# A change to a kernel

A Trainium2 kernel in raw Bass. Each change is traced through the code before it is run; then its result is given, and at the end why.

## The inputs

From the reference program:

~~~python
kernel_name = 'mk_seq_postln_d1_jaxref_r4_4be0c8'
_drawn_inputs = setup_inputs
def setup_inputs(seed: int=0):
    np.random.seed(seed)
    _w = jnp.asarray
    def _L0_attn_setup():
        import jax, jax.numpy as jnp
        import numpy as np
        D_MODEL = 256
        NHEAD = 16
        WIN = 128
        key = jax.random.key(seed)
        k0, k1, k2 = jax.random.split(key, 3)
        B, S = (4, 1024)
        x = jax.random.normal(k0, (B, S, D_MODEL), dtype=jnp.float32)
        Wqkv = jax.random.normal(k1, (D_MODEL, 3 * D_MODEL), dtype=jnp.float32) * 0.02
        bqkv = jnp.zeros((3 * D_MODEL,), dtype=jnp.float32)
        Wout = jax.random.normal(k2, (D_MODEL, D_MODEL), dtype=jnp.float32) * 0.02
        bout = jnp.zeros((D_MODEL,), dtype=jnp.float32)
        return {'x': x, 'Wqkv': Wqkv, 'bqkv': bqkv, 'Wout': Wout, 'bout': bout}
    _L0_attn_in = _L0_attn_setup()
    def _L0_ffn_setup():
        import jax, jax.numpy as jnp
        import numpy as np
        EPS = 1e-05
        def _quantize(W):
            gamma = jnp.mean(jnp.abs(W))
            return jnp.clip(jnp.round(W / (gamma + EPS)), -1.0, 1.0)
        key = jax.random.key(seed)
        k_x, k_w1, k_b1, k_w2, k_b2 = jax.random.split(key, 5)
        n_embd = 256
        d_ff = 4 * n_embd
        B, S = (4, 1024)
        bound1 = 1.0 / np.sqrt(n_embd)
        bound2 = 1.0 / np.sqrt(d_ff)
        x = jax.random.normal(k_x, (B, S, n_embd), dtype=jnp.float32)
        W1 = jax.random.uniform(k_w1, (d_ff, n_embd), jnp.float32, -bound1, bound1)
        b1 = jax.random.uniform(k_b1, (d_ff,), jnp.float32, -bound1, bound1)
        W2 = jax.random.uniform(k_w2, (n_embd, d_ff), jnp.float32, -bound2, bound2)
        b2 = jax.random.uniform(k_b2, (n_embd,), jnp.float32, -bound2, bound2)
        return {'x': x, 'W1': W1, 'b1': b1, 'W2': W2, 'b2': b2}
    _L0_ffn_in = _L0_ffn_setup()
    _d = {'L0_attn_x': _L0_attn_in['x'], 'L0_attn_Wqkv': _L0_attn_in['Wqkv'], 'L0_attn_bqkv': _L0_attn_in['bqkv'], 'L0_attn_Wout': _L0_attn_in['Wout'], 'L0_attn_bout': _L0_attn_in['bout'], 'L0_ffn_W1': _L0_ffn_in['W1'], 'L0_ffn_b1': _L0_ffn_in['b1'], 'L0_ffn_W2': _L0_ffn_in['W2'], 'L0_ffn_b2': _L0_ffn_in['b2']}
    _x0 = _d['L0_attn_x']
    _d['L0_attn_x'] = jax.random.normal(jax.random.fold_in(jax.random.key(seed), 1), (16, 512, 256), dtype=_x0.dtype)
    del _x0
    return _d
def setup_inputs(seed=0):
    import zlib
    import numpy as np
    out = dict(_drawn_inputs(seed))
    spreads = {'L0_attn_bqkv': (0.0, 0.1), 'L0_attn_bout': (0.0, 0.1)}
    factors = {'L0_attn_Wqkv': 8.0, 'L0_ffn_b1': 21.92, 'L0_ffn_b2': 64.0}
    for name, (base, spread) in spreads.items():
        noise = np.random.default_rng([zlib.crc32(name.encode()), seed]).standard_normal(out[name].shape)
        drawn = base * np.exp(spread * noise) if base else spread * noise
        out[name] = jnp.asarray(drawn.astype(out[name].dtype))
    for name, factor in factors.items():
        out[name] = (out[name] * factor).astype(out[name].dtype)
    return out
~~~

## The kernel

This version passes the check below. Parts that the changes do not touch are left out, as marked.

~~~python
from contextlib import ExitStack
import concourse.bass as bass
from concourse import mybir
F32 = mybir.dt.float32
F32R = mybir.dt.float32r
ALU = mybir.AluOpType
ACT = mybir.ActivationFunctionType
P = 128
B, S, D = 16, 512, 256
H, DH, W = 16, 16, 128
FF = 1024
NB = S // W
KC = D // P
FC = FF // P
QUADS = H // 4
TB = S // P
# ... lines 17 to 45 stand in the diff
def banks():
    out, n = {}, 0
    for v in range(QUADS):
        for step in SIDE[v]:
            if name_of(step) in USES_BANK:
                out[(v, step)] = n % N_SHARED
# ... lines 52 to 58 stand in the diff
        total = sum(COST.get(name_of(s), (0, 0))[0] for s in SIDE[v])
        units = [((i + SCORES_AT[0]) / UNITS * total * SCORES_AT[1], "scores", i) for i in range(UNITS)]
        units += [((i + MAXIMA_AT[0]) / UNITS * total * MAXIMA_AT[1], "max", i) for i in range(UNITS)]
        units.sort()
        at, slot = 0, []
        for s in SIDE[v]:
            cost, places = COST.get(name_of(s), (0, 0))
            slot.append([(int((pos - at) / cost * places), kind, i)
                         for pos, kind, i in units if cost and at <= pos < at + cost])
            at += cost
        out.append(slot)
# ... lines 70 to 75 stand in the diff
    return 0 <= at < B, 1 <= at <= B, 0 <= at + 1 < B, 0 <= at + 2 < B
def row_of(v, step, at):
    attn, post, nxt, nxt2 = stages(at)
    name = name_of(step)
    if name in POST:
        return (-1, None) if post else None
    if name in ("qk", "vp"):
        return (1, None) if nxt else None
# ... lines 84 to 89 stand in the diff
            return (0, v + 1) if attn else None
        return (1, 0) if nxt else None
    if v == 0:
        return (-1, 3) if post else None
    return (0, v - 1) if attn else None
def max_quad(v, at):
    attn, _, nxt, _ = stages(at)
    if v < 2:
        return (0, v + 2) if attn else None
    return (1, v - 2) if nxt else None
def dve_order(v):
    out, late, maxima = [], [], 0
# ... lines 102 to 104 left out
    for step, woven in zip(SIDE[v], WOVEN[v]):
        while late and (any(name_of(s) == NEEDS.get(name_of(step)) for _, s in late)
                        or name_of(step) in USES_BANK and len(late) >= N_SHARED):
            out.append(("side", late.pop(0)[1]))
        for _, kind, i in woven:
            if kind == "max":
# ... lines 111 to 117 stand in the diff
    return out
def steps(step):
    for row in range(-2, B + 1):
        step(row, row)
def postln_layer(nc, xT, x, wqkv, bqk, bv, wout, bout, w1T, b1, w2T, b2, out):
    ctx = ExitStack()
    with ctx:
        def sb(name, shape, dt=F32):
            return ctx.enter_context(nc.sbuf_tensor(name, shape, dt))
        def sem(name):
            return ctx.enter_context(nc.semaphore(name))
        WQKV = [sb("wqkv_hi", [P, KC, 3 * D], F32R), sb("wqkv_lo", [P, KC, 3 * D], F32R)]
# ... lines 130 to 136 stand in the diff
        BOUT = sb("bout_rep", [P, D])
        B2 = sb("b2_rep", [P, D])
        IDN = sb("identity", [P, P])
# ... lines 140 to 144 left out
        SQ = sb("q_stack", [P, 8, S], F32R)
        SK = [sb("k_stack_top", [P, 8, S], F32R), sb("k_stack_bottom", [P, 8, S], F32R)]
        VN = sb("v_next", [P, TB, D])
# ... lines 148 to 155 stand in the diff
        X1 = sb("x1", [P, TB, D])
        HID = [sb("hid_hi", [P, FC, S // 2], F32R), sb("hid_lo", [P, FC, S // 2], F32R)]
        RMAX = sb("rmax", [P, 4, NB])
        NMW = sb("neg_max", [P, 72])
        NM = NMW[:, 0:8 * NB].rearrange("p (a g n) -> p a g n", a=2, g=4)
        NMT = sb("neg_maxT", [8 * NB, W], F32R)
        ST = sb("ln_stats", [P, TB, 6])
        MV1 = sb("ln1_mv", [P, TB, 2])
        MV2 = sb("ln2_mv", [P, TB, 2])
        VE = sb("var_eps", [P, TB])
        HALF = sb("minus_half", [P, TB])
        RS1 = sb("ln1_rstd", [P, TB])
        NEG1 = sb("ln1_neg_mean", [P, TB])
        NMR1 = sb("ln1_neg_mean_rstd", [P, TB])
# ... lines 170 to 174 left out
        PST = [bank("st_a"), bank("st_b")]
        PMX = [bank(f"mx{i}") for i in range(N_MAX)]
        PG = [bank(f"shared{n}") for n in range(N_SHARED)]
        FLAT = "p c n -> p (c n)"
        PRF = PR[:, 1].rearrange("p g w -> p (g w)")
# ... lines 180 to 189 stand in the diff
        s_w1 = sem("w1_in")
# ... lines 191 to 193 left out
        s_const = sem("constants")
        s_blank = sem("blank_constants")
# ... lines 196 to 202 stand in the diff
        s_wsplit_h = sem("weights_hi")
        s_wsplit_l = sem("weights_lo")
# ... lines 205 to 216 left out
        s_mxr = sem("max_read")
        s_nmh = sem("neg_max_hi")
        s_nm = sem("neg_max_done")
        s_nmtf = sem("neg_maxT_full")
        s_nmt = sem("neg_maxT_done")
        s_nmin = [sem(f"neg_max_in{v}") for v in range(4)]
        s_stf = sem("scores_full")
        s_exp = sem("exp_done")
# ... lines 225 to 234 stand in the diff
        s_xrb = sem("x_residual_biased")
        s_opf = sem("out_proj_full")
        s_y = sem("y_done")
        s_st1 = sem("ln1_stats_done")
# ... lines 239 to 251 stand in the diff
        s_z = sem("z_done")
        s_st2 = sem("ln2_stats_done")
# ... lines 254 to 260 stand in the diff
            sp.dma_start(WQRAW, wqkv.rearrange("(c p) n -> p c n", p=P)).then_inc(s_wq, 16)
            sp.dma_start(BQK[:, :], bqk).then_inc(s_small, 16)
            sp.dma_start(BV[:, :], bv).then_inc(s_small, 16)
            def more_weights():
                for k in range(2):
                    sp.dma_start(W1RAW[k], w1T[P * k:P * k + P]).then_inc(s_w1, 16)
# ... lines 267 to 273 stand in the diff
                c, ih = v // 2, v % 2
                sp.wait_ge(s_qkh, 4 * r + 2 * c + 2)
                sp.wait_ge(s_qkl, 4 * r + 2 * c + 2)
                if first and v == 0:
                    sp.wait_ge(s_ones, 32)
                if not first:
                    sp.wait_ge(s_stf, 12 * (4 * r - 4 + v) + 12)
                if not (first and v < 2):
                    sp.wait_ge(s_mxf, 12 * (4 * r + v - 2) + 12)
# ... lines 283 to 288 left out
            def step(b, at):
                attn, post, nxt, nxt2 = stages(at)
                if nxt2:
                    if at != -2:
                        sp.wait_ge(s_xl, b + 2)
                    sp.dma_start(XRAW[:, :, :], xT[b + 2:b + 3].rearrange("a (c p) t -> p (a c) t", p=P)) \
                        .then_inc(s_x, 16)
                if at == -2:
                    more_weights()
                    sp.wait_ge(s_const, CONSTANTS)
# ... lines 299 to 308 stand in the diff
                    if v > 0 and nxt:
                        stack(b + 1, v - 1, at == -1)
# ... lines 311 to 320 stand in the diff
                    if q is not None:
                        r, vq = b + q[0], q[1]
                        sp.wait_ge(s_nmt, 4 * r + vq + 1)
                        if at is None or 4 * (at + q[0]) + vq > 1:
                            sp.wait_ge(s_stf, 12 * (4 * r + vq - 1))
# ... lines 326 to 339 stand in the diff
            pe.wait_ge(s_wsplit_h, 1)
            pe.wait_ge(s_wsplit_l, 1)
            def weight_totals():
                pe.wait_ge(s_abs, 3)
                pe.matmul(PMX[0][:, 0:2], ONES, ABS[:, 0:2], start=True, stop=False)
                pe.matmul(PMX[0][:, 0:1], ONES, ABS[:, 2:3], start=False, stop=True).then_inc(s_gam, 1)
                pe.wait_ge(s_thr, 1)
            reader = [None] * N_SHARED
# ... lines 348 to 352 left out
            def scores(b, v, i, at):
# ... lines 354 to 362 left out
                for m in BLOCKS[u]:
                    _, _, q0, n = PCOL[m]
                    col = n * (m == 0)
                    mm = pe.matmul(PST[i % 2][:, col:col + n], SK[c][:, hd, W * m:W * m + W],
                                   SQ[:, hd, q0:q0 + n], start=True, stop=True)
                mm.then_inc(s_stf, 1)
            def max_scores(r, v, i, first):
                g, u = i // 3, i % 3
                c, hd = v // 2, 4 * (v % 2) + g
                rows = slice(0, 112)
                if i == 0:
# ... lines 374 to 389 stand in the diff
                name = name_of(step)
                r = b + dr
                first = at is not None and at + dr == 0
                G, n = None, BANK.get((v, step))
                if n is not None:
                    G = PG[n] if name == "pvb" else bank_free(n, b)
                if name == "pva" or name == "pvb":
# ... lines 397 to 400 left out
                    for m in ((0, 1) if name == "pva" else (2, 3)):
                        col, pitch, q0, width = PCOL[m]
                        for g in range(4):
                            lo = col + pitch * (g % 2)
                            mm = pe.matmul(G[32 * g:32 * g + 32, q0:q0 + width], VAUG[:, vq, m, g, :],
                                           PR[:, vq % 2, g // 2, lo:lo + width], start=(m == 0), stop=(m == 3),
                                           skip_group_check=True)
# ... lines 408 to 425 stand in the diff
                        pe.wait_ge(s_xh, 2 * r + 2)
                        pe.wait_ge(s_xl, r + 1)
                    cols = slice(P * j, P * j + P)
# ... lines 429 to 431 left out
                elif name == "vp":
                    i = step[1]
                    for t in (2 * i, 2 * i + 1):
                        mm = split3(G[:, D * (t % 2):D * (t % 2) + D],
                                    lambda a, kc: XT[a][:, kc, P * t:P * t + P],
# ... lines 437 to 498 stand in the diff
                                               W2Q[:, f, :], start=(f == 0 and a == 0),
                                               stop=(f == FC - 1 and a == 1))
                    mm.then_inc(s_f2f, 1)
                    reader[n] = (s_z, 2, hf + 1, dr)
            def step(b, at):
                attn = stages(at)[0]
# ... lines 505 to 519 left out
                        def passed():
                            units(places[0] + 1)
# ... lines 522 to 531 left out
        def _(act):
            act.wait_ge(s_wq, 16)
            act.activation(WQKV[0][:, :, :], WQRAW, ACT.Identity).then_inc(s_wsplit_h, 1)
            def weight_sums(i):
# ... lines 536 to 540 left out
                else:
                    act.wait_ge(s_w2, 16)
# ... lines 543 to 559 stand in the diff
                act.wait_ge(s_stf, 12 * q + i + 1)
                act.activation(PR[:, v % 2, g // 2, lo:lo + n], PST[i % 2][:, 0:n], ACT.Exp, scale=SCALE) \
                    .then_inc(s_exp, 1)
            def side_work(v, step, b, dr, vq, at):
                name = name_of(step)
                r = b + dr
                first = at is not None and at + dr == 0
                n = BANK.get((v, step))
                G = PG[n] if n is not None else None
# ... lines 569 to 585 left out
                elif name == "vp":
# ... lines 587 to 590 left out
                    act.activation(VN[:, 2 * i:2 * i + 2, :].rearrange("p t d -> p (t d)"), G[:, :],
                                   ACT.Identity).then_inc(s_v, 1)
                elif name == "nmt":
                    q = 4 * r + vq
# ... lines 595 to 622 stand in the diff
                    act.wait_ge(s_opf, 2 * r + 2)
                    act.activation(X1T[0][:, i, :], G[:, :], ACT.Identity).then_inc(s_x1h, 1)
# ... lines 625 to 634 stand in the diff
                    if at == -1 and v == 0:
                        weight_sums(0)
                    for k, (step, woven) in enumerate(zip(SIDE[v], WOVEN[v])):
# ... lines 638 to 648 stand in the diff
        def _(dve):
            dve.memset(VAUG[:, :, :, :, :], 1.0).then_inc(s_const, 1)
            dve.memset(NMW[:, :], 0.0).then_inc(s_const, 1)
            dve.memset(SQ[:, :, :].bitcast(F32), 1.0).then_inc(s_const, 1)
            dve.wait_ge(s_wsplit_h, 1)
# ... lines 654 to 664 stand in the diff
                    .then_inc(s_dconst, 1)
                dve.wait_ge(s_dconst, 1)
                dve.tensor_scalar(THR[:, 2:4], THR[:, 0:2], -0.5, None, ALU.mult).then_inc(s_dconst, 1)
                dve.wait_ge(s_dconst, 2)
                dve.tensor_scalar(THR[:, 0:2], THR[:, 0:2], 0.5, None, ALU.mult).then_inc(s_thr, 1)
# ... lines 670 to 701 left out
            def side_work(v, step, b, dr, vq, at):
# ... lines 703 to 706 left out
                G = PG[n] if n is not None else None
                if step == ("xs", 1) and first:
                    dve.wait_ge(s_xh, 2)
                    dve.tensor_tensor(XT[1][:, :, :], XRAW[:, :, :], XT[0][:, :, :].bitcast(F32),
                                      ALU.subtract).then_inc(s_xl, 1)
                elif name == "qk":
                    j = step[1]
                    dve.wait_ge(s_qkh, 4 * r + j + 1)
# ... lines 715 to 738 stand in the diff
                    i = step[1]
# ... lines 740 to 742 left out
                    dve.tensor_tensor(y, G[:, :].rearrange("p (t d) -> p t d", t=2), y, ALU.add) \
                        .then_inc(s_y, 1)
# ... lines 745 to 764 stand in the diff
                    dve.tensor_tensor(X1T[1][:, i, :], G[:, :], X1T[0][:, i, :].bitcast(F32), ALU.subtract) \
                        .then_inc(s_x1l, 1)
                elif name == "f1":
# ... lines 768 to 775 stand in the diff
                    dve.wait_ge(s_x1b, r + 1)
                    z = X1[:, 2 * hf:2 * hf + 2, :]
                    dve.tensor_tensor(z, G[:, :].rearrange("p (t d) -> p t d", t=2), z, ALU.add) \
                        .then_inc(s_z, 1)
                elif name == "ln2":
                    t, hf = step[1], step[1] // 2
                    dve.wait_ge(s_mv1, 4 * r + 4)
# ... lines 783 to 816 left out
        def _(pool):
# ... lines 818 to 820 left out
            pool.affine_select(out=IDN[:, :], in_=IDN[:, :], compare_op=ALU.not_equal, fill=1.0, base=0,
                               pattern=[[-1, P]], channel_multiplier=1).then_inc(s_const, 1)
            pool.affine_select(out=BAND[:, 0:W], in_=BAND[:, 0:W], compare_op=ALU.is_ge, fill=MASKED, base=0,
                               pattern=[[1, W]], channel_multiplier=-1).then_inc(s_const, 1)
            pool.affine_select(out=BAND[:, 2 * W:3 * W], in_=BAND[:, 2 * W:3 * W], compare_op=ALU.is_ge,
                               fill=MASKED, base=0, pattern=[[-1, W]], channel_multiplier=1) \
# ... lines 827 to 833 stand in the diff
            def mask(b, v, g):
# ... lines 835 to 841 left out
                for pr_after, n in ((inner[:, :, 2 * W:3 * W], 4), (outer[:, :, 3 * W:4 * W], 2)):
                    last = pool.affine_select(out=pr_after, in_=pr_after, compare_op=ALU.is_ge, fill=0.0, base=0,
                                              pattern=[[0, n], [-1, W]], channel_multiplier=1)
                last.then_inc(s_mask, 1)
            def v_in_place(r, v, first):
# ... lines 847 to 853 stand in the diff
                name = name_of(step)
                r = b + dr
                first = at is not None and at + dr == 0
                if step == ("xs", 1) and not first:
                    pool.wait_ge(s_xh, 2 * r + 2)
                    pool.tensor_tensor(XT[1][:, :, :], XRAW[:, :, :], XT[0][:, :, :].bitcast(F32),
                                       ALU.subtract).then_inc(s_xl, 1)
                elif name == "xr":
                    pool.wait_ge(s_xr, 16 * r + 16)
                    if first:
# ... lines 864 to 878 stand in the diff
                                       ALU.add).then_inc(s_x1b, 1)
                elif name == "ln2" and step[1] % 2 == 1:
                    hf = step[1] // 2
# ... lines 882 to 888 stand in the diff
                    pool.wait_ge(s_rs2, 2 * r + hf + 1)
                    for t in (2 * hf, 2 * hf + 1):
                        pool.tensor_scalar(X1[:, t, :], X1[:, t, :], MV2[:, t, 0:1], RS2[:, t:t + 1],
                                           ALU.subtract, ALU.mult).then_inc(s_o, 1)
            def step(b, at):
                attn = stages(at)[0]
# ... lines 895 to 938 left out
~~~

## The check

Each version is built for the chip and then run in the instruction-level simulator with its race detector on. The run must end, and the outputs must be finite and agree with the reference within bounds. A version can fail by a data race, a semaphore race, a deadlock, NaN or inf, wrong values, a read of memory that it has not written, or a refusal by the build. The simulator fills memory that was never written with NaN and refuses most reads of bytes that still belong to an earlier tile.

## Change 1, to the kernel above

~~~diff
--- before.py
+++ after.py
@@ -17,29 +17,28 @@
 EPS = 1e-5
 SCALE = 1.0 / 16.0
 MASKED = -1e30
-CONSTANTS = 11
+CONSTANTS = 10
 PCOL = {1: (0, 384, 0, 384), 2: (768, 384, 128, 384), 3: (1536, 512, 256, 256), 0: (1792, 512, 0, 256)}
 PW = 2560
 SIDE = [
-    [("qk", 0), "nmt", "pva", "pvb", ("vp", 0), "ut", ("vp", 1), ("ot", 0), ("ot", 1), ("qk", 1), ("op", 0),
-     ("op", 1)],
-    [("ln1", 0), ("ln1", 1), ("ln1", 2), ("qk", 2), "nmt", ("ln1", 3), "pva", "pvb", ("x1", 0), ("x1", 1),
-     ("x1", 2), ("x1", 3), "ut", ("x1t", 0), ("x1t", 1), ("qk", 3), ("f1", 0, 0)],
-    [("f1", 0, 1), ("xs", 0), "nmt", ("f1", 0, 2), ("xs", 1), ("f1", 0, 3), "pva", "pvb", ("f2", 0), "ut",
-     ("f1", 1, 0)],
-    [("f1", 1, 1), "nmt", "xr", ("ln2", 0), ("ln2", 1), ("f1", 1, 2), ("f1", 1, 3), "pva", "pvb",
-     ("f2", 1), "ut", ("ln2", 2), ("ln2", 3)],
+    [("qk", 0), "nmt", "pva", "pvb", ("vp", 0), ("ot", 0), ("qk", 1), ("vp", 1), ("od", 1), ("ot", 1), ("op", 0),
+     ("ln1", 0), ("ln1", 1), ("op", 1)],
+    [("ln1", 2), ("ln1", 3), ("qk", 2), "nmt", "pva", "pvb", ("x1", 0), ("x1", 1), ("x1", 2), ("x1", 3), ("qk", 3),
+     ("x1t", 0), ("x1t", 1), ("f1", 0, 0)],
+    [("f1", 0, 1), ("xs", 0), "nmt", ("f1", 0, 2), ("xs", 1), ("f1", 0, 3), "pva", "pvb", ("f2", 0), ("f1", 1, 0)],
+    [("od", 0), ("f1", 1, 1), "nmt", "xr", ("ln2", 0), ("ln2", 1), ("f1", 1, 2), ("f1", 1, 3), "pva", "pvb",
+     ("f2", 1), ("ln2", 2), ("ln2", 3)],
 ]
-COST = {"qk": (3072, 6), "vp": (3072, 12), "op": (3072, 12), "ut": (1024, 4), "ot": (1024, 4), "x1t": (1024, 4),
-        "nmt": (256, 1), "f1": (2560, 10), "f2": (8192, 32), "pva": (2200, 1), "pvb": (2200, 1)}
+COST = {"qk": (3072, 6), "vp": (3072, 12), "op": (3072, 12), "x1t": (1024, 4),
+        "nmt": (256, 1), "f1": (2048, 8), "f2": (8192, 32), "pva": (2200, 1), "pvb": (2200, 1)}
 UNITS = 12
 BLOCKS = ((1,), (2,), (3, 0))
 N_MAX = 3
 SCORES_AT = (0.72, 0.92)
 MAXIMA_AT = (0.36, 0.96)
-LAG = {"ln1": 1, "ln2": 1, "qk": 1, "ot": 1, "x1t": 0, "f1": 0, "op": 1, "ut": 0, "f2": 1}
+LAG = {"ln1": 0, "ln2": 1, "qk": 1, "od": 0, "ot": 1, "x1t": 0, "f1": 0, "op": 0, "f2": 1}
 N_SHARED = 6 - N_MAX
-USES_BANK = {"pva", "ut", "qk", "ot", "op", "vp", "x1t", "f1", "f2", "nmt"}
+USES_BANK = {"pva", "qk", "op", "vp", "x1t", "f1", "f2"}
 POST = {"ot", "op", "ln1", "x1", "x1t", "f1", "f2", "ln2"}
 def name_of(step):
     return step if isinstance(step, str) else step[0]
@@ -52,7 +51,7 @@
                 n += 1
         out[(v, "pvb")] = out[(v, "pva")]
     return out
-NEEDS = {"ot": "ut", "op": "ot", "f1": "x1t", "f2": "f1"}
+NEEDS = {"ot": "od", "op": "ot", "f1": "x1t", "f2": "f1"}
 def weave():
     out = []
     for v in range(QUADS):
@@ -70,6 +69,21 @@
     return out
 BANK = banks()
 WOVEN = weave()
+def units_before(v, step, kind):
+    return sum(k == kind for woven in WOVEN[v][:SIDE[v].index(step)] for _, k, _ in woven)
+NMT_AT = [units_before(v, "nmt", "max") for v in range(QUADS)]
+assert max(NMT_AT) < UNITS
+def ffn_steps_in_u():
+    out, n, last = [], 0, 0
+    for v in range(QUADS):
+        for step in SIDE[v]:
+            if name_of(step) == "f1":
+                n += 1
+                last = n if step[2] % 2 == 0 else last
+            if step == "pvb":
+                out.append(last)
+    return out
+U_FFN = ffn_steps_in_u()
 def stages(at):
     if at is None:
         return True, True, True, True
@@ -84,6 +98,10 @@
     if name == "xs":
         return (2, None) if nxt2 else None
     if name == "xr":
+        return (0, None) if attn else None
+    if name == "od":
+        if v == 0:
+            return (-1, None) if post else None
         return (0, None) if attn else None
     if name == "nmt":
         if v < 3:
@@ -111,7 +129,7 @@
                 out.append(("max", i))
                 maxima += 1
                 due(maxima)
-        after = late[-1][0] + 1 if late and name_of(late[-1][1]) == name_of(step) in ("ln1", "ln2") else 0
+        after = late[-1][0] + 1 if late and name_of(late[-1][1]) == name_of(step) == "ln2" else 0
         late.append((max(maxima + LAG.get(name_of(step), 0), after), step))
         due(maxima)
     due(UNITS + 100)
@@ -130,7 +148,7 @@
         WOUT = [sb("wout_hi", [P, KC, D], F32R), sb("wout_lo", [P, KC, D], F32R)]
         W1Q = sb("w1q", [P, KC, FF], F32R)
         W2Q = sb("w2q", [P, FC, D], F32R)
-        B1 = sb("b1_rows", [P, FF], F32R)
+        B1C = sb("b1_cols", [P, FC])
         ONES2 = sb("ones_rows", [P, P], F32R)
         BQK = sb("bqk", [P, 4])
         BV = sb("bv_cols", [P, KC])
@@ -148,8 +166,9 @@
         VAUG = sb("v_aug", [P, QUADS, TB, 4, 32])
         PR = sb("probs", [P, 2, 2, PW])
         U = sb("u", [P, S])
-        RC = sb("recip", [P, TB * 4])
-        ON = sb("o_norm", [P, TB, D])
+        OC = sb("o_cols", [P, KC, S])
+        SC = sb("sums_cols", [P, S])
+        H32 = sb("hidden", [P, S])
         OT = [sb("oT_x1T_hi", [P, KC, S], F32R), sb("oT_x1T_lo", [P, KC, S], F32R)]
         X1T = OT
         Y = sb("y", [P, TB, D])
@@ -180,10 +199,9 @@
         HALF_W = KC * FF // 2
         WQRAW = PRF[:, 0:KC * 3 * D].rearrange("p (c n) -> p c n", c=KC)
         WORAW = PRF[:, KC * 3 * D:KC * 4 * D].rearrange("p (c n) -> p c n", c=KC)
-        W1RAW = [X1[:, :, :].rearrange(FLAT), ON[:, :, :].rearrange(FLAT)]
+        W1RAW = [X1[:, :, :].rearrange(FLAT), OC[:, :, :].rearrange(FLAT)]
         W2AT = KC * 4 * D
         W2RAW = [PRF[:, W2AT + HALF_W * k:W2AT + HALF_W * (k + 1)] for k in range(2)]
-        B1R = PRF[0:1, W2AT + 2 * HALF_W:W2AT + 2 * HALF_W + FF]
         QTMP = X1T[0][:, :, :].rearrange(FLAT)
         QUANTISED = [(1, 0), (1, 1), (0, 1), (0, 0)]
         s_wq = sem("wqkv_in")
@@ -196,7 +214,6 @@
         s_dconst = sem("threshold_steps")
         s_wo = sem("wout_b1_in")
         s_b2 = sem("bout_b2_in")
-        s_b1 = sem("b1_lo_in")
         s_abs = sem("abs_sums_done")
         s_gam = sem("abs_totals_full")
         s_thr = sem("thresholds_done")
@@ -225,10 +242,9 @@
         s_mask = sem("mask_done")
         s_pvf = sem("pv_full")
         s_u = sem("u_done")
-        s_utf = sem("uT_full")
+        s_uin = sem("u_and_sums_in")
         s_rc = sem("recip_done")
-        s_on = sem("o_norm_done")
-        s_otf = sem("oT_full")
+        s_od = sem("o_divided")
         s_oth = sem("oT_hi_done")
         s_otl = sem("oT_lo_done")
         s_xr = sem("x_residual_in")
@@ -239,13 +255,16 @@
         s_mv1 = sem("ln1_mv_done")
         s_ve = sem("var_eps_done")
         s_rs1 = sem("ln1_rstd_done")
+        s_neg = sem("ln1_neg_mean_done")
         s_nmr = sem("neg_mean_rstd")
-        s_x1 = sem("x1_done")
+        s_x1a = sem("x1_done_by_act")
+        s_x1d = sem("x1_done_by_dve")
         s_x1tf = sem("x1T_full")
         s_x1h = sem("x1T_hi_done")
         s_x1l = sem("x1T_lo_done")
         s_x1b = sem("x1_biased")
         s_f1f = sem("ffn1_full")
+        s_hr = sem("hidden_relu_done")
         s_hh = sem("hidden_hi_done")
         s_hl = sem("hidden_lo_done")
         s_f2f = sem("ffn2_full")
@@ -254,7 +273,7 @@
         s_mv2 = sem("ln2_mv_done")
         s_rs2 = sem("ln2_rstd_done")
         s_o = sem("out_done")
-        s_od = sem("out_stored")
+        s_out = sem("out_stored")
         block = ctx.enter_context(nc.Block())
         @block.sync
         def _(sp):
@@ -267,7 +286,7 @@
                 w2_place = PRF[:, W2AT:W2AT + 2 * HALF_W].rearrange("p (c n) -> p c n", c=FC)
                 sp.dma_start(w2_place, w2T.rearrange("(c p) n -> p c n", p=P)).then_inc(s_w2, 16)
                 sp.dma_start(WORAW, wout.rearrange("(c p) n -> p c n", p=P)).then_inc(s_wo, 16)
-                sp.dma_start(B1R, b1[None, :]).then_inc(s_wo, 16)
+                sp.dma_start(B1C[:, :], b1.rearrange("(c p) -> p c", p=P), allow_slow_non_contiguous=True).then_inc(s_b2, 16)
                 sp.dma_start(BOUT[:, :], bout[None, :].to_broadcast([P, D])).then_inc(s_b2, 16)
                 sp.dma_start(B2[:, :], b2[None, :].to_broadcast([P, D])).then_inc(s_b2, 16)
             def stack(r, v, first):
@@ -299,10 +318,6 @@
                     for c in range(2):
                         sp.dma_start(SK[c][124 + 2 * c:126 + 2 * c, :, :].bitcast(F32), SQ[0:2, :, :].bitcast(F32)) \
                             .then_inc(s_ones, 16)
-                if at == 0:
-                    sp.wait_ge(s_wsplit_l, 3)
-                    sp.dma_start(B1[1:2, :].bitcast(F32), Y[0:1, :, :].rearrange("p t d -> p (t d)")) \
-                        .then_inc(s_b1, 16)
                 for v in range(QUADS):
                     if v == 0 and attn:
                         stack(b, 3, at == 0)
@@ -311,10 +326,9 @@
                     if v == 3 and post:
                         store(b, 0)
                     if v == 2 and attn:
-                        if at == 0:
-                            sp.wait_ge(s_b1, 16)
-                        else:
-                            sp.wait_ge(s_x1, 4 * b)
+                        if at > 0:
+                            sp.wait_ge(s_x1a, 2 * b)
+                            sp.wait_ge(s_x1d, 2 * b)
                         sp.dma_start(Y[:, :, :], x[b:b + 1].rearrange("a (t p) d -> p (a t) d", p=P)) \
                             .then_inc(s_xr, 16)
                     q = row_of(v, "nmt", at)
@@ -326,14 +340,28 @@
                         c, ih = vq // 2, vq % 2
                         rows = SQ[124 + 2 * c:126 + 2 * c, 4 * ih:4 * ih + 4, :].bitcast(F32)
                         sp.dma_start(rows.rearrange("a g (n q) -> a (g n) q", n=NB), NMT[:, :].bitcast(F32)).then_inc(s_nmin[vq], 16)
+                    q = row_of(v, "pvb", at)
+                    if q is not None:
+                        columns(b + q[0], q[1])
                 if post:
                     store(b, 1)
+            def columns(r, vq):
+                i, q = vq // 2, 4 * r + vq
+                rows = slice(64 * (vq % 2), 64 * (vq % 2) + 64)
+                sp.wait_ge(s_u, q + 1)
+                if 2 * r + i > 0:
+                    sp.wait_ge(s_od, 2 * r + i)
+                if r > 0:
+                    sp.wait_ge(s_oth, 2 * r + i - 1)
+                    sp.wait_ge(s_otl, 2 * r + i - 1)
+                sp.dma_start(OC[rows, i, :], U[0:P:2, :]).then_inc(s_uin, 16)
+                sp.dma_start(SC[rows, :], U[1:P:2, :]).then_inc(s_uin, 16)
             def store(b, hf):
                 sp.wait_ge(s_o, 4 * (b - 1) + 2 * hf + 2)
                 sp.dma_start(out[b - 1:b, 256 * hf:256 * hf + 256].rearrange("a (t p) d -> p (a t) d", p=P),
-                             X1[:, 2 * hf:2 * hf + 2, :]).then_inc(s_od, 16)
+                             X1[:, 2 * hf:2 * hf + 2, :]).then_inc(s_out, 16)
             steps(step)
-            sp.wait_ge(s_od, 32 * B)
+            sp.wait_ge(s_out, 32 * B)
         @block.tensor
         def _(pe):
             pe.wait_ge(s_const, CONSTANTS)
@@ -374,16 +402,20 @@
                     pe.wait_ge(s_stk[v], 96 * r + 96)
                 if not (first and v == 0 and i < N_MAX):
                     pe.wait_ge(s_mxr, 12 * (4 * r + v) + i - N_MAX + 1)
+                if i == NMT_AT[(v + 2) % 4] and not (first and v == 0):
+                    pe.wait_ge(s_nmt, 4 * r + v)
                 for m in BLOCKS[u]:
                     _, _, k0, n = PCOL[m]
                     col = n * (m == 0)
                     mm = pe.matmul(PMX[i % N_MAX][:, col:col + n], SQ[rows, hd, W * m:W * m + W],
                                    SK[c][rows, hd, k0:k0 + n], start=True, stop=True)
                 mm.then_inc(s_mxf, 1)
-            def split3(ps, lhs, rhs, passed):
+            def split3(ps, lhs, rhs, passed, chunk=None):
                 terms = [(a, z, kc) for kc in range(KC) for a, z in ((0, 0), (1, 0), (0, 1))]
                 for n, (a, z, kc) in enumerate(terms):
                     passed()
+                    if chunk is not None and n % 3 == 0:
+                        chunk(kc)
                     mm = pe.matmul(ps, lhs(a, kc), rhs(z, kc), start=(n == 0), stop=(n == len(terms) - 1))
                 return mm
             def side_work(v, step, b, dr, vq, at, passed):
@@ -408,18 +440,12 @@
                     if name == "pvb":
                         mm.then_inc(s_pvf, 1)
                         reader[n] = (s_u, 4, vq + 1, dr)
-                elif name == "ut":
-                    pe.wait_ge(s_u, 4 * r + vq + 1)
-                    for t in range(TB):
-                        passed()
-                        mm = pe.transpose(G[:, P * t:P * t + P], U[:, P * t:P * t + P], IDN[:, :])
-                    mm.then_inc(s_utf, 1)
-                    reader[n] = (s_on, 4, vq + 1, dr)
                 elif name == "nmt":
-                    pe.wait_ge(s_nm, 4 * r + vq + 1)
-                    pe.transpose(G[0:72, 0:W], NMW[:, :], IDN[:, :]) \
-                        .then_inc(s_nmtf, 1)
-                    reader[n] = (s_nmt, 4, vq + 1, dr)
+                    q, i = 4 * r + vq, NMT_AT[v]
+                    pe.wait_ge(s_nm, q + 1)
+                    if i >= N_MAX and max_quad(v, at) is not None:
+                        pe.wait_ge(s_mxr, 12 * (q + 1) + i - N_MAX + 1)
+                    pe.transpose(PMX[i % N_MAX][0:72, 0:W], NMW[:, :], IDN[:, :]).then_inc(s_nmtf, 1)
                 elif name == "qk":
                     j = step[1]
                     if j == 0:
@@ -437,62 +463,53 @@
                                     lambda z, kc: WQKV[z][:, kc, 2 * D:3 * D], passed)
                     mm.then_inc(s_vf, 1)
                     reader[n] = (s_v, 2, i + 1, dr)
-                elif name == "ot":
-                    i = step[1]
-                    pe.wait_ge(s_on, 4 * r + 4)
-                    for t in range(TB):
-                        passed()
-                        mm = pe.transpose(G[:, P * t:P * t + P], ON[:, t, P * i:P * i + P], IDN[:, :])
-                    mm.then_inc(s_otf, 1)
-                    reader[n] = (s_otl, 2, i + 1, dr)
                 elif name == "op":
                     i = step[1]
-                    pe.wait_ge(s_oth, 2 * r + 2)
-                    pe.wait_ge(s_otl, 2 * r + 2)
                     if first and i == 0:
                         pe.wait_ge(s_wsplit_h, 2)
                         pe.wait_ge(s_wsplit_l, 2)
+                    def oT_half(kc):
+                        pe.wait_ge(s_oth, 2 * r + kc + 1)
+                        pe.wait_ge(s_otl, 2 * r + kc + 1)
                     for t in (2 * i, 2 * i + 1):
                         mm = split3(G[:, D * (t % 2):D * (t % 2) + D],
                                     lambda a, kc: OT[a][:, kc, P * t:P * t + P],
-                                    lambda z, kc: WOUT[z][:, kc, :], passed)
+                                    lambda z, kc: WOUT[z][:, kc, :], passed,
+                                    oT_half if i == 0 and t == 0 else None)
                     mm.then_inc(s_opf, 1)
                     reader[n] = (s_y, 2, i + 1, dr)
                 elif name == "x1t":
                     i = step[1]
-                    pe.wait_ge(s_x1, 4 * r + 4)
                     for t in range(TB):
                         passed()
+                        if i == 0:
+                            pe.wait_ge((s_x1a, s_x1d)[t % 2], 2 * r + 1 + t // 2)
                         mm = pe.transpose(G[:, P * t:P * t + P], X1[:, t, P * i:P * i + P], IDN[:, :])
                     mm.then_inc(s_x1tf, 1)
                     reader[n] = (s_x1l, 2, i + 1, dr)
                 elif name == "f1":
                     hf, p = step[1], step[2]
-                    pe.wait_ge(s_x1h, 2 * r + 2)
-                    pe.wait_ge(s_x1l, 2 * r + 2)
                     if first and hf == 0 and p == 0:
                         pe.wait_ge(s_quant, 4)
-                        pe.wait_ge(s_wsplit_h, 3)
-                        pe.wait_ge(s_b1, 16)
                     for k, f in enumerate((2 * p, 2 * p + 1)):
-                        ps = G[:, 256 * k:256 * k + 256]
-                        passed()
-                        pe.matmul(ps.rearrange("p (a t) -> p a t", a=2), B1[:, P * f:P * f + P],
-                                  ONES2[:, None, :].to_broadcast([P, 2, P]), start=True, stop=False)
                         for kc in range(KC):
+                            if hf == 0 and p == 0 and k == 0:
+                                pe.wait_ge(s_x1h, 2 * r + kc + 1)
+                                pe.wait_ge(s_x1l, 2 * r + kc + 1)
                             for a in range(2):
                                 passed()
-                                mm = pe.matmul(ps, W1Q[:, kc, P * f:P * f + P],
+                                mm = pe.matmul(G[:, 256 * k:256 * k + 256], W1Q[:, kc, P * f:P * f + P],
                                                X1T[a][:, kc, 256 * hf:256 * hf + 256],
-                                               start=False, stop=(kc == KC - 1 and a == 1))
+                                               start=(kc == 0 and a == 0), stop=(kc == KC - 1 and a == 1))
                     mm.then_inc(s_f1f, 1)
-                    reader[n] = (s_hl, 8, 4 * hf + p + 1, dr)
+                    reader[n] = (s_hr, 8, 4 * hf + p + 1, dr)
                 elif name == "f2":
                     hf = step[1]
-                    pe.wait_ge(s_hh, 8 * r + 4 * hf + 4)
-                    pe.wait_ge(s_hl, 8 * r + 4 * hf + 4)
                     for t in range(2):
                         for f in range(FC):
+                            if t == 0 and f % 2 == 0:
+                                pe.wait_ge(s_hh, 8 * r + 4 * hf + f // 2 + 1)
+                                pe.wait_ge(s_hl, 8 * r + 4 * hf + f // 2 + 1)
                             for a in range(2):
                                 passed()
                                 mm = pe.matmul(G[:, D * t:D * t + D], HID[a][:, f, P * t:P * t + P],
@@ -543,17 +560,16 @@
                     raw = PRF[:, W2AT:W2AT + 2 * HALF_W]
                     act.activation(W2Q[:, :, :].rearrange(FLAT), raw, ACT.Abs, accum_out=ABS[:, 1:2]).then_inc(s_abs, 1)
             def other_weights():
-                act.wait_ge(s_wo, 32)
+                act.wait_ge(s_wo, 16)
                 act.wait_ge(s_const, CONSTANTS)
                 act.activation(WOUT[0][:, :, :], WORAW, ACT.Identity).then_inc(s_wsplit_h, 1)
-                act.activation(B1[0:1, :], B1R, ACT.Identity).then_inc(s_wsplit_h, 1)
             def exp(b, v, i, at):
                 q = 4 * b + v
                 g, u = i // 3, i % 3
                 if i == 0 and not (at == 0 and v < 2):
                     act.wait_ge(s_pvf, q - 1)
                 if at == 0 and v == 1 and i == 0:
-                    act.wait_ge(s_wsplit_l, 3)
+                    act.wait_ge(s_wsplit_l, 2)
                     act.wait_ge(s_quant, 2)
                 first, n = ((0, 384), (768, 384), (1536, 512))[u]
                 lo = first + n * (g % 2)
@@ -595,28 +611,30 @@
                     act.wait_ge(s_nmtf, q + 1)
                     if not (first and vq == 0):
                         act.wait_ge(s_nmin[(vq + 3) % 4], 16 * r + (0 if vq == 0 else 16))
-                    act.activation(NMT[:, :], G[0:8 * NB, 0:W], ACT.Identity).then_inc(s_nmt, 1)
+                    act.activation(NMT[:, :], PMX[NMT_AT[v] % N_MAX][0:8 * NB, 0:W], ACT.Identity).then_inc(s_nmt, 1)
                 elif name == "pvb":
                     q = 4 * r + vq
                     act.wait_ge(s_pvf, q + 1)
                     if not (first and vq == 0):
-                        act.wait_ge(s_utf, q)
+                        act.wait_ge(s_uin, 32 * q)
+                    if b > 0 and 8 * (b - 1) + U_FFN[v] > 0:
+                        act.wait_ge(s_hl, 8 * (b - 1) + U_FFN[v])
                     act.activation(U[:, :], G[:, :], ACT.Identity).then_inc(s_u, 1)
                 elif name == "ot":
                     i = step[1]
-                    act.wait_ge(s_otf, 2 * r + i + 1)
+                    act.wait_ge(s_od, 2 * r + i + 1)
                     if first:
                         act.wait_ge(s_quant, 4)
                     else:
                         act.wait_ge(s_f1f, 8 * r)
-                    act.activation(OT[0][:, i, :], G[:, :], ACT.Identity, bias=BV[:, i:i + 1]).then_inc(s_oth, 1)
+                    act.activation(OT[0][:, i, :], OC[:, i, :], ACT.Identity, bias=BV[:, i:i + 1]).then_inc(s_oth, 1)
                 elif name == "x1" and step[1] % 2 == 0:
                     t = step[1]
-                    act.wait_ge(s_nmr, 2 * r + 2)
+                    act.wait_ge(s_nmr, 2 * r + t // 2 + 1)
                     if not first:
-                        act.wait_ge(s_od, 32 * r)
+                        act.wait_ge(s_out, 32 * r)
                     act.activation(X1[:, t, :], Y[:, t, :], ACT.Identity, bias=NMR1[:, t:t + 1],
-                                   scale=RS1[:, t:t + 1]).then_inc(s_x1, 1)
+                                   scale=RS1[:, t:t + 1]).then_inc(s_x1a, 1)
                 elif name == "x1t":
                     i = step[1]
                     act.wait_ge(s_x1tf, 2 * r + i + 1)
@@ -625,10 +643,22 @@
                 elif name == "f1":
                     hf, p = step[1], step[2]
                     act.wait_ge(s_f1f, 8 * r + 4 * hf + p + 1)
+                    if first and hf == 0 and p == 0:
+                        act.wait_ge(s_b2, 48)
                     if not (first and hf == 0):
                         act.wait_ge(s_f2f, 2 * r + hf)
-                    act.activation(HID[0][:, 2 * p:2 * p + 2, :].rearrange("p f t -> p (f t)"), G[:, :],
-                                   ACT.Relu).then_inc(s_hh, 1)
+                    n, H = 8 * r + 4 * hf + p, (U, H32)[p % 2]
+                    if p % 2 == 0:
+                        act.wait_ge(s_uin, 32 * min(4 * b + v - (SIDE[v].index(step) < SIDE[v].index("pvb")), 4 * B))
+                    if n > 1:
+                        act.wait_ge(s_hl, n - 1)
+                    for k, f in enumerate((2 * p, 2 * p + 1)):
+                        last = act.activation(H[:, 256 * k:256 * k + 256], G[:, 256 * k:256 * k + 256], ACT.Relu,
+                                              bias=B1C[:, f:f + 1])
+                    last.then_inc(s_hr, 1)
+                    act.wait_ge(s_hr, n + 1)
+                    act.activation(HID[0][:, 2 * p:2 * p + 2, :].rearrange("p f t -> p (f t)"), H[:, :],
+                                   ACT.Identity).then_inc(s_hh, 1)
             def step(b, at):
                 attn = stages(at)[0]
                 for v in range(QUADS):
@@ -638,11 +668,14 @@
                         if at == -1 and v == 0 and k == 1:
                             weight_sums(1)
                             other_weights()
+                        row = row_of(v, step, at)
+                        before = name_of(step) in ("nmt", "pvb")
+                        if row is not None and before:
+                            side_work(v, step, b, *row, at)
                         for _, kind, i in woven:
                             if kind == "scores" and attn:
                                 exp(b, v, i, at)
-                        row = row_of(v, step, at)
-                        if row is not None:
+                        if row is not None and not before:
                             side_work(v, step, b, *row, at)
             steps(step)
         @block.vector
@@ -654,11 +687,9 @@
             dve.tensor_tensor(WQKV[1][:, :, :], WQRAW, WQKV[0][:, :, :].bitcast(F32), ALU.subtract) \
                 .then_inc(s_wsplit_l, 1)
             def other_weights():
-                dve.wait_ge(s_wsplit_h, 3)
+                dve.wait_ge(s_wsplit_h, 2)
                 dve.tensor_tensor(WOUT[1][:, :, :], WORAW, WOUT[0][:, :, :].bitcast(F32), ALU.subtract) \
                     .then_inc(s_wsplit_l, 1)
-                dve.tensor_tensor(Y[0:1, :, :].rearrange("p t d -> p (t d)"), B1R, B1[0:1, :].bitcast(F32),
-                                  ALU.subtract).then_inc(s_wsplit_l, 1)
             def thresholds():
                 dve.wait_ge(s_gam, 1)
                 dve.tensor_scalar(THR[:, 0:2], PMX[0][:, 0:2], 1.0 / (D * FF), EPS, ALU.mult, ALU.add) \
@@ -715,24 +746,17 @@
                     dve.scalar_tensor_tensor(QK[j][1][:, :], G[:, :], BQK[:, j:j + 1],
                                              QK[j][0][:, :].bitcast(F32), ALU.add, ALU.subtract) \
                         .then_inc(s_qkl, 1)
-                elif name == "ut":
-                    q = 4 * r + vq
-                    dve.wait_ge(s_utf, q + 1)
-                    if not (first and vq == 0):
-                        dve.wait_ge(s_on, q)
-                    sums = G[:, :].rearrange("p (a e) -> p a e", e=32)
-                    dve.reciprocal(RC[:, :], sums[:, :, 16]).then_inc(s_rc, 1)
-                    dve.wait_ge(s_rc, q + 1)
-                    if vq == 0 and not first:
-                        dve.wait_ge(s_otf, 2 * r)
-                    dve.tensor_tensor(ON[:, :, 64 * vq:64 * vq + 64].rearrange("p t (g d) -> p t g d", g=4),
-                                      sums[:, :, 0:16].rearrange("p (t g) d -> p t g d", t=TB),
-                                      RC[:, :].rearrange("p (t g) -> p t g", t=TB)[:, :, :, None]
-                                      .to_broadcast([P, TB, 4, DH]), ALU.mult).then_inc(s_on, 1)
+                elif name == "od":
+                    i = step[1]
+                    dve.wait_ge(s_uin, 128 * r + 64 * i + 64)
+                    dve.reciprocal(SC[:, :], SC[:, :]).then_inc(s_rc, 1)
+                    if i == 1:
+                        dve.wait_ge(s_rc, 2 * r + 2)
+                        dve.tensor_tensor(OC[:, i, :], OC[:, i, :], SC[:, :], ALU.mult).then_inc(s_od, 1)
                 elif name == "ot":
                     i = step[1]
                     dve.wait_ge(s_oth, 2 * r + i + 1)
-                    dve.scalar_tensor_tensor(OT[1][:, i, :], G[:, :], BV[:, i:i + 1], OT[0][:, i, :].bitcast(F32),
+                    dve.scalar_tensor_tensor(OT[1][:, i, :], OC[:, i, :], BV[:, i:i + 1], OT[0][:, i, :].bitcast(F32),
                                              ALU.add, ALU.subtract) \
                         .then_inc(s_otl, 1)
                 elif name == "op":
@@ -745,20 +769,21 @@
                 elif name == "ln1":
                     if not first:
                         dve.wait_ge(s_mv2, 4 * r)
-                        dve.wait_ge(s_x1, 4 * r)
+                        dve.wait_ge(s_x1a, 2 * r)
+                        dve.wait_ge(s_x1d, 2 * r)
                     t = step[1]
                     dve.wait_ge(s_y, 2 * r + 1 + t // 2)
                     dve.bn_stats(ST[:, t, :], Y[:, t, :]).then_inc(s_st1, 1)
-                    for t in {0: (), 3: (2, 3)}.get(t, (t - 1,)):
+                    for t in ((t - 1, t) if t % 2 else ()):
                         dve.wait_ge(s_st1, 4 * r + 1 + t)
                         dve.bn_aggr(MV1[:, t, :], ST[:, t, :]).then_inc(s_mv1, 1)
                 elif name == "x1" and step[1] % 2 == 1:
                     t = step[1]
-                    dve.wait_ge(s_rs1, r + 1)
+                    dve.wait_ge(s_rs1, 2 * r + t // 2 + 1)
                     if not first:
-                        dve.wait_ge(s_od, 32 * r)
+                        dve.wait_ge(s_out, 32 * r)
                     dve.tensor_scalar(X1[:, t, :], Y[:, t, :], MV1[:, t, 0:1], RS1[:, t:t + 1],
-                                      ALU.subtract, ALU.mult).then_inc(s_x1, 1)
+                                      ALU.subtract, ALU.mult).then_inc(s_x1d, 1)
                 elif name == "x1t":
                     i = step[1]
                     dve.wait_ge(s_x1h, 2 * r + i + 1)
@@ -768,8 +793,8 @@
                     hf, p = step[1], step[2]
                     dve.wait_ge(s_hh, 8 * r + 4 * hf + p + 1)
                     pair = [h[:, 2 * p:2 * p + 2, :].rearrange("p f t -> p (f t)") for h in HID]
-                    dve.scalar_tensor_tensor(pair[1], G[:, :], 0.0, pair[0].bitcast(F32), ALU.max,
-                                             ALU.subtract).then_inc(s_hl, 1)
+                    dve.tensor_tensor(pair[1], (U, H32)[p % 2][:, :], pair[0].bitcast(F32), ALU.subtract) \
+                        .then_inc(s_hl, 1)
                 elif name == "f2":
                     hf = step[1]
                     dve.wait_ge(s_f2f, 2 * r + hf + 1)
@@ -827,7 +852,6 @@
                 .then_inc(s_const, 1)
             pool.memset(HALF[:, :], -0.5).then_inc(s_const, 1)
             pool.memset(ONES2[:, :].bitcast(F32), 1.0).then_inc(s_const, 1)
-            pool.memset(B1[:, :].bitcast(F32), 0.0).then_inc(s_const, 1)
             for half in SK:
                 pool.memset(half[:, :, :].bitcast(F32), 0.0).then_inc(s_const, 1)
             pool.wait_ge(s_const, CONSTANTS)
@@ -847,7 +871,7 @@
                 pool.wait_ge(s_v, 2 * r + 2)
                 if not first:
                     pool.wait_ge(s_pvf, 4 * (r - 1) + v + 1)
-                pool.tensor_copy(VAUG[:, v, :, :, 0:DH],
+                pool.tensor_copy(VAUG[:, v, :, :, 0:2 * DH:2],
                                  VN[:, :, 64 * v:64 * v + 64].rearrange("p t (g d) -> p t g d", g=4)) \
                     .then_inc(s_va, 1)
             def side_work(v, step, b, dr, vq, at):
@@ -864,15 +888,20 @@
                         pool.wait_ge(s_b2, 32)
                     pool.tensor_tensor(Y[:, :, :], Y[:, :, :], BOUT[:, None, :].to_broadcast([P, TB, D]),
                                        ALU.add).then_inc(s_xrb, 1)
-                elif step == ("ln1", 3):
-                    pool.wait_ge(s_mv1, 4 * r + 4)
-                    pool.tensor_scalar(VE[:, :], MV1[:, :, 1], 1.0, EPS, ALU.mult, ALU.add).then_inc(s_ve, 1)
-                    pool.wait_ge(s_ve, 3 * r + 1)
-                    pool.tensor_tensor(RS1[:, :], VE[:, :], HALF[:, :], ALU.pow).then_inc(s_rs1, 1)
-                    pool.tensor_scalar(NEG1[:, :], MV1[:, :, 0], -1.0, None, ALU.mult).then_inc(s_nmr, 1)
-                    pool.wait_ge(s_rs1, r + 1)
-                    pool.wait_ge(s_nmr, 2 * r + 1)
-                    pool.tensor_tensor(NMR1[:, :], NEG1[:, :], RS1[:, :], ALU.mult).then_inc(s_nmr, 1)
+                elif name == "ln1" and step[1] % 2 == 1:
+                    hf = step[1] // 2
+                    two = slice(2 * hf, 2 * hf + 2)
+                    pool.wait_ge(s_mv1, 4 * r + 2 * hf + 2)
+                    pool.tensor_scalar(VE[:, two], MV1[:, two, 1], 1.0, EPS, ALU.mult, ALU.add).then_inc(s_ve, 1)
+                    pool.tensor_scalar(NEG1[:, two], MV1[:, two, 0], -1.0, None, ALU.mult).then_inc(s_neg, 1)
+                    pool.wait_ge(s_ve, 4 * r + 1 + hf)
+                    pool.tensor_tensor(RS1[:, two], VE[:, two], HALF[:, two], ALU.pow).then_inc(s_rs1, 1)
+                    pool.wait_ge(s_neg, 2 * r + hf + 1)
+                    pool.wait_ge(s_rs1, 2 * r + hf + 1)
+                    pool.tensor_tensor(NMR1[:, two], NEG1[:, two], RS1[:, two], ALU.mult).then_inc(s_nmr, 1)
+                elif step == ("od", 0):
+                    pool.wait_ge(s_rc, 2 * r + 1)
+                    pool.tensor_tensor(OC[:, 0, :], OC[:, 0, :], SC[:, :], ALU.mult).then_inc(s_od, 1)
                 elif name == "x1t" and step[1] == 1:
                     pool.wait_ge(s_x1tf, 2 * r + 2)
                     pool.tensor_tensor(X1[:, :, :], X1[:, :, :], B2[:, None, :].to_broadcast([P, TB, D]),
@@ -882,7 +911,7 @@
                     two = slice(2 * hf, 2 * hf + 2)
                     pool.wait_ge(s_mv2, 4 * r + 2 * hf + 2)
                     pool.tensor_scalar(VE[:, two], MV2[:, two, 1], 1.0, EPS, ALU.mult, ALU.add).then_inc(s_ve, 1)
-                    pool.wait_ge(s_ve, 3 * r + 2 + hf)
+                    pool.wait_ge(s_ve, 4 * r + 3 + hf)
                     pool.tensor_tensor(RS2[:, two], VE[:, two], HALF[:, two], ALU.pow).then_inc(s_rs2, 1)
                     if at == B:
                         return
~~~

### Trace

1. The hunks in order.
 - `CONSTANTS` 11 to 10; `SIDE`, `COST`, `LAG`, `USES_BANK` and `NEEDS` lose `ut` and gain `od`.
 - `NMT_AT`, `U_FFN` and a `row_of` arm for `od` are added; the `ln1` exception leaves `dve_order`.
 - `B1` rows become `B1C` [128, 8]; `RC` and `ON` go; `OC`, `SC` and `H32` come; `B1R` goes.
 - Semaphores `s_b1`, `s_utf`, `s_on`, `s_otf`, `s_x1` go; `s_uin`, `s_od` (new meaning), `s_neg`, `s_x1a`, `s_x1d`, `s_hr`, `s_out` come.
 - SP: the b1 DMA moves to `B1C` and `s_b2`; `columns` moves `U` into `OC` and `SC`; the `x` load waits on `s_x1a` and `s_x1d`.
 - PE: `nmt` transposes into `PMX`; `split3` gets per-chunk waits; `f1` loses its bias matmul; `f2` waits by pair.
 - ACT: `s_wo` 16; `U`, `OT`, `X1`, and `f1` with bias through `U` or `H32`.
 - DVE: `od`, `ot`, `ln1`, `x1`, `f1` altered. Pool: `v_in_place` stride 2, `ln1` by halves, `od` 0, `s_ve` counts.

2. Constants and weight splits. Removing `pool.memset(B1[:, :].bitcast(F32), 0.0)` takes one increment, agreeing with 11 to 10. `s_wsplit_h` now ends at 2 (WQKV, WOUT) and `s_wsplit_l` at 2. The waits are 2 in DVE `other_weights`, 2 in PE `op`, and 2 in `exp`. `s_wo` has one DMA left and `act.wait_ge(s_wo, 16)`. All four agree.

3. Values and sums. `VAUG[:, v, :, :, 0:2 * DH:2]` fills even columns of each 32; odd ones keep the memset 1.0. PV output row 32g+2d is then head g's value d and row 32g+2d+1 its sum. `U[0:P:2, :]` gives 64 rows, row 16g+d, and `U[1:P:2, :]` the matching sums. The destination rows are 64·(vq%2) upward in chunk vq//2, which matches feature 64·vq+16g+d. The partition stride is in dim 0. The layout holds.

4. Can `SC` or `OC` be overwritten early? For r = 0: vq = 0 and 1 raise `s_uin` to 64. DVE `od` 0 waits for 128·0+64 and raises `s_rc` to 1; Pool waits `s_rc` 1, multiplies and raises `s_od` to 1. SP for vq = 2 has i = 1 and waits `s_od` 1 before issuing, so no extra increment can satisfy the wait for 64. `od` 1 waits 128, then `s_rc` 2, and raises `s_od` to 2; r = 1, vq = 0 waits `s_od` 2 and both `s_oth` and `s_otl` 1. The last row, r = 15, waits `s_uin` 2048 = 32·64. ACT rewrites `U` for q after `s_uin` 32q, when exactly 32q has been issued. This ring is closed.

5. `U` shared with `f1`. At v = 1, `f1` (0,0) follows `pvb`, so ACT waits 32·(4b+1); columns for (b, vq 0) are number 4b+1. At v = 2, before `pvb`, the index is again 4b+1. At v = 3, before `pvb`, it is 4b+2. At b = 16 the `min` caps at 64 pairs. A later `pvb` overwrites `U` after `s_hl` reaches 8(b-1)+`U_FFN[v]`, where `U_FFN` is 0 at v = 0, 1 at v = 2 counting the last even p before its `pvb` (p = 2 gives 3), and so on. ACT's own second pass waits `s_hr` n+1. The reuse is covered.

6. Correction to step 5's wording: at v = 2, `f1` steps (0,1), (0,2), (0,3) precede `pvb`, so n runs 2, 3, 4 and `last` is 3. At v = 3 the steps (1,0), (1,1), (1,2), (1,3) make `last` 7. The conclusion stands.

7. Layer norm counts. `s_ve` rises twice in `ln1` (4r+1, 4r+2) and twice in `ln2` (4r+3, 4r+4); the waits are `4 * r + 1 + hf` and `4 * r + 3 + hf`. `s_rs1`, `s_neg` and `s_nmr` rise 2 per row and are awaited at 2r+hf+1. X1 tiles 0 and 2 come from ACT, 1 and 3 from DVE, and PE waits `(s_x1a, s_x1d)[t % 2]` at 2r+1+t//2. These agree.

8. `nmt` in `PMX`. The bank is `i % N_MAX` with i = `NMT_AT[v]`; PE waits for the readers up to that slot, and `max_scores` at that same i waits `s_nmt` 4r+v before reusing it. For max row (0, v+2) and nmt row (0, v-1), q+1 equals 4b+v, the awaited value. Closed.

9. Who completes `s_b2`? `more_weights` now issues three DMAs on it: `sp.dma_start(B1C[:, :], ...).then_inc(s_b2, 16)`, then `BOUT`, then `B2`. The final value is 48. ACT waits `act.wait_ge(s_b2, 48)` in its first `f1`. Pool's `xr` with `first` keeps `pool.wait_ge(s_b2, 32)` and then reads `BOUT[:, None, :]`. Before the change 32 was the full count of two DMAs. Now 32 can come from `B1C` plus `B2`, or from a mixture of per-engine increments of all three. The Trainium skill's DMA page (DMA: Bandwidth & Descriptors) says completion is not FIFO per issuing engine, and that two DMAs in flight sharing a semaphore can meet a wait early. Issue order B1C, BOUT, B2 therefore does not help.

10. Does something else order `BOUT` before Pool's `xr`? `xr` runs at `at` = 0, v = 3, row (0). The only wait for 48 is ACT's `f1` with `first`, which has dr = -1 and so falls at `at` = 1, v = 1, one step later. SP's `s_xr` DMA precedes `xr` but is on the same queue without a wait on `s_b2`. Nothing else printed waits on it. `x1t` 1 reads `B2` on Pool at `at` = 1, v = 1, and its printed lines wait only on `s_x1tf`; ACT's 48 comes in `f1` (0,0), after that. The exposure stands for both buffers.

11. Kind of fault. Three unordered completions feed one semaphore, and a wait asks for a partial sum of 32. That wait can be met by different increments, whatever the timing. The unguarded read of `BOUT` follows from it as a data race, while the values would probably still be right, since the loads are issued long before `at` = 0.

12. Weighing. The rings of `U`, `OC`, `SC` and `PMX` close with counted waits. The one open place is Pool's stale `s_b2` threshold of 32 against a total of 48. The forecast is that the detector reports the ambiguous wait as a semaphore race, with a data race on `BOUT` as the second reading.

Verdict before the run: it fails with a semaphore race (chance of passing: 8 in 100).

### Result

The version passed the check.

## Why change 1 passed

A near version deadlocked:

~~~text
DeadlockException: Deadlock detected!
simulate(): machine quiescent with 33 timeline(s) still parked — deadlock:
  core 0 I-10880: parked on SemWait { wait: SyncWait { sync_type: semaphore, id: 114, ant_name: Some("weights_lo"), wait_mode: sem_ge_imm, wait_value: Some(3), wait_reg: None }, receive_overhead_ns: 4 }
  core 0 I-120: parked on SemWait { wait: SyncWait { sync_type: semaphore, id: 134, ant_name: Some("neg_maxT_done"), wait_mode: sem_ge_imm, wait_value: Some(3), wait_reg: None }, receive_overhead_ns: 0 }
[cut]
~~~

From that version to this one:

~~~diff
--- before.py
+++ after.py
@@ -570,5 +570,5 @@
                     act.wait_ge(s_pvf, q - 1)
                 if at == 0 and v == 1 and i == 0:
-                    act.wait_ge(s_wsplit_l, 3)
+                    act.wait_ge(s_wsplit_l, 2)
                     act.wait_ge(s_quant, 2)
                 first, n = ((0, 384), (768, 384), (1536, 512))[u]
~~~

The easiest break is the retired third increment of `s_wsplit_l`. The change deletes the DVE subtraction of `B1R`, so two increments remain: the `WQKV[1]` split and the `WOUT[1]` split. `act.wait_ge(s_wsplit_l, 2)` in `exp` asks for exactly those. It keeps exp of v = 1 from writing `PR[:, 1]` while DVE still reads `WQRAW` and `WORAW`, both views of `PR[:, 1]`.

The near version kept 3. The message shows I-10880 parked on `weights_lo` with wait value 3, which is that line. I-120, parked on `neg_maxT_done` at 3, is likely SP's `sp.wait_ge(s_nmt, 4 * r + vq + 1)` with r = 0 and vq = 2, blocked downstream. The rule comes from the code and the message: a wait above the total of all increments never ends.

The stale `pool.wait_ge(s_b2, 32)` was accepted. The likely reason is that the `s_xr` load that Pool also awaits is issued after `B1C`, `BOUT` and `B2` on the same queue and, like them, runs on all 16 engines. No message states the reason. The Trainium skill's page on DMA bandwidth and descriptors says completion is not FIFO per issuing engine, but also that each engine's increment lands only after every earlier write from that engine; the chip was not run.

The trace in hindsight. Steps 9 to 11 went wrong. They took the lack of a fixed completion order as enough for a race and called `pool.wait_ge(s_b2, 32)` a semaphore race. What was assumed is that nothing Pool had waited for before it covered these three DMAs. The printed order `B1C`, `BOUT`, `B2` does not by itself make 32 sufficient for `BOUT`, but the later `s_xr` load that step 10 named does cover `BOUT` and `B2`: it is on the same queue, runs on all 16 engines, and Pool awaits its full 16 just before. The stale 32 no longer asks for the full total of 48.

Step 2 did reach the line that the near version breaks, counting two increments against the wait of 2 in `exp`, but did not say which bytes it protects.

Step 8 has a false row. `nmt` at v < 3 is (0, v+1), since `SIDE` work (0, v-1) belongs to `pva` and `pvb`. So q + 1 is 4b+v+2, which equals the `4 * r + v` awaited by `max_scores` for quad v+2. The conclusion stands.

Step 1 is wrong that `COST` and `USES_BANK` gain `od`: only `SIDE`, `LAG` and `NEEDS` do, and `USES_BANK` also loses `ot` and `nmt`. Step 5's `U_FFN` of 1 at v = 2 is false; step 6 corrects it to 3, but it places `f1` (1,0) at v = 3, while `SIDE` has it at v = 2 after `pvb`. The value 7 at v = 3 is right.

To carry over. When a change removes or adds a producer on a counted semaphore, recount the total and compare every wait on it. A threshold above the total deadlocks; one that has become a partial sum of several DMAs depends on completion order, unless an earlier wait of the same engine already covers those DMAs, or the increments left out are ordered after the wait or after the increments that it counts.
